# A change to a kernel

A Trainium2 kernel in raw Bass. Each change is traced through the code before it is run; then its result is given, and at the end why.

## The inputs

From the reference program:

~~~python
kernel_name = 'mk_decoder_preln_d1_seqx_r8_65db7a'
~~~

The reference program's inputs, by name, type and shape:

~~~text
x: float32 [16, 64, 512]
ctx_4096: float32 [16, 64, 512]
L0_attn_w_q: float32 [512, 4096]
L0_attn_w_k: float32 [512, 1024]
L0_attn_w_v: float32 [512, 1024]
L0_attn_w_o: float32 [4096, 512]
L0_attn_w_lq: float32 [512, 128]
L0_attn_w_lk: float32 [128, 4096]
L0_attn_w_lv: float32 [512, 4096]
L0_attn_w_lo: float32 [4096, 512]
L0_xattn_Wq: float32 [512, 64]
L0_xattn_Wk: float32 [512, 64]
L0_xattn_Wv: float32 [512, 64]
L0_xattn_Wo: float32 [64, 512]
L0_xattn_bo: float32 [64]
L0_xattn_g: float32 [1, 64, 1]
L0_ffn_w_gate: float32 [1376, 512]
L0_ffn_w_up: float32 [1376, 512]
L0_ffn_w_down: float32 [512, 1376]
L0_ffn_ri_in: int32 [512]
L0_ffn_ri_mid: int32 [1376]
~~~

## The kernel

This version passes the check below. Parts that the changes do not touch are left out, as marked.

~~~python
from contextlib import ExitStack
import numpy as np
import concourse.bass as bass
from concourse import mybir
P = 128
BATCH, SEQ, DM = 16, 64, 512
TOK = BATCH * SEQ
NT = TOK // P
KT = DM // P
HEADS, KVH, HD = 32, 8, 128
GROUP = HEADS // KVH
HB = 2 * GROUP
ITERS = HEADS // HB
SCALE = 1.0 / float(np.sqrt(HD))
WS = 64.0
# ... lines 16 to 21 stand in the diff
F32 = mybir.dt.float32
F16 = mybir.dt.float16
I32 = mybir.dt.int32
C_ID, C_COS, C_SIN, C_MASK, C_ONES, C_PICK, C_IOTA, C_END = 0, 128, 192, 256, 320, 352, 480, 484
# ... lines 26 to 45 left out
class Chain:
    def __init__(self, engine, sem):
        self.engine, self.sem, self.base, self.n = engine, sem, 0, 0
# ... lines 49 to 51 left out
    def mark(self, instruction):
        self.n += 1
        instruction.then_inc(self.sem, 1)
# ... lines 55 to 60 left out
def layernorm_finish(chain, nc, st, mv, rs):
    chain.wait()
    for t in range(NT):
        chain.mark(nc.vector.bn_aggr(mv[:, t, :], st[:, t, :]))
    chain.wait()
    return nc.vector.tensor_scalar(rs[:, :], mv[:, :, 1], EPS, None, ALU.add)
def layernorm_stats(dve, chain, nc, X, st, mv, rs, loaded=None):
    for t in range(NT):
        if loaded:
# ... lines 70 to 76 stand in the diff
        def ps(name, shape, dt=F32):
            return ctx.enter_context(nc.psum_tensor(name, shape, dt))
        ident = const[:, C_ID:C_ID + P]
        cos8 = const[:, C_COS:C_COS + SEQ].unsqueeze(1).to_broadcast([P, BATCH, SEQ])
        mask = const[:, C_MASK:C_MASK + SEQ].unsqueeze(1).to_broadcast([P, 2 * NT, SEQ])
# ... lines 82 to 90 stand in the diff
        kv_raw = sb("kv_raw", [P, 2 * KT, P])
        kv16 = sb("kv16", [P, 2, 2 * KT, P], F16)
# ... lines 93 to 96 left out
        k_raw = sb("k_raw", [P, TOK])
# ... lines 98 to 101 left out
        keys = sb("keys", [P, 4, TOK])
        kT, lkT = keys[:, 0:2, :], keys[:, 2:4, :]
# ... lines 104 to 117 stand in the diff
            return aT[:, hl, kind, 2 * c:2 * c + 2, a, :]
# ... lines 119 to 126 left out
        def batch_columns(t, s):
            c = (t // 2) * 2 * P + s * P + (t % 2) * SEQ
            return slice(c, c + SEQ)
# ... lines 130 to 136 stand in the diff
            return ap.rearrange("p (b n) -> p b n", n=2 * P)
        def wide(bank):
            return bank[:, :, :].rearrange("p (k m) n -> p k (m n)", m=2)
        const_loaded, wlq_loaded = sem("const_loaded"), sem("wlq_loaded")
        w_loaded = [sem("w_loaded0"), sem("w_loaded1")]
        kv_loaded, o_loaded = sem("kv_loaded"), sem("o_loaded")
        dve_own = sem("dve_own")
        var_ready, root_ready, xn_ready = sem("var_ready"), sem("root_ready"), sem("xn_ready")
        xt_psum, xt_hi, xt_lo = sem("xt_psum"), sem("xt_hi"), sem("xt_lo")
        wlq_hi, wlq_lo, lq_psum, lq_hi, lq_lo = (sem(n) for n in ("wlq_hi", "wlq_lo", "lq_psum", "lq_hi", "lq_lo"))
        wt_hi, wt_lo, kv_hi, kv_lo, o_hi, o_lo = (sem(n) for n in ("wt_hi", "wt_lo", "kv_hi", "kv_lo", "o_hi", "o_lo"))
        pj_full, pj_free = sem("pj_full"), sem("pj_free")
        q_roped, lk_roped, k_roped = sem("q_roped"), sem("lk_roped"), sem("k_roped")
        s_full, shifted, exp_done, p_ready = sem("s_full"), sem("shifted"), sem("exp_done"), sem("p_ready")
        t_full, t_free = sem("t_full"), sem("t_free")
# ... lines 152 to 157 stand in the diff
        PJ_PRO = 10
# ... lines 159 to 168 left out
        block = ctx.enter_context(nc.Block())
        @block.sync
        def _(sp):
# ... lines 172 to 188 left out
            def body(it, first, last):
                for h in range(HB):
# ... lines 191 to 195 left out
                    if h % 4 == 0 and not (last and g == 1):
                        sp.wait_ge(kv_hi, it * 2 + g + 1)
                        sp.wait_ge(kv_lo, it * 2 + g + 1)
                        load_kv(it * 2 + g + 1)
                    if h % 4 == 1 and not (first and g == 0):
                        sp.wait_ge(o_lo, 2 * (it * 2 + g))
                        load_o(it * 2 + g)
            body(0, True, False)
# ... lines 204 to 213 stand in the diff
            act.dma_start(const[:, :], const_in[:, 0:C_COMMON]).then_inc(const_loaded, 16)
            act.sem_inc(pj_free, 2)
            act.sem_inc(t_free, 2)
            act.wait_ge(var_ready, 1)
            nc.scalar.activation(rs[:, :], rs[:, :], ACT.Sqrt).then_inc(root_ready, 1)
# ... lines 219 to 259 left out
            def body(it, last):
                for h in range(HB):
# ... lines 262 to 266 left out
                    if more:
# ... lines 268 to 272 left out
                            take_swapped(base, k + c, q_raw, q_swap, c)
# ... lines 274 to 279 stand in the diff
                        act.wait_ge(w_loaded[h % 2], (it * (HB // 2) + h // 2 + 2) * 48)
                        hi_of(w16[:, h % 2, 0], w_raw[:, h % 2]).then_inc(wt_hi, 1)
                    if a == 1 and not (last and g == 1):
                        act.wait_ge(kv_loaded, (it * 2 + g + 2) * 32)
                        hi_of(kv16[:, 0], kv_raw[:, :]).then_inc(kv_hi, 1)
                    if more:
                        take(base, k + 4, lv[:, (h + 1) % 2, 0, 0:4, :], 1 / WS)
                    for kind in range(2):
                        act.wait_ge(t_full, it * T_BODY + 2 * h + kind + 1)
# ... lines 289 to 294 stand in the diff
                    if a == 3:
# ... lines 296 to 304 stand in the diff
            def lo_of(dst, src, hi, scale):
# ... lines 306 to 364 left out
            def x_add(tile, index):
                dve.wait_ge(out_full, index + 1)
                t = token_tile(tile)
                nc.vector.scalar_tensor_tensor(X[:, t, :], OB[tile % 2][:, :], 1 / WS, X[:, t, :],
                                               ALU.mult, ALU.add).then_inc(x_added, 1)
            def o_low(group):
                for part in range(2):
# ... lines 372 to 377 stand in the diff
                    n = it * HB + h
                    g, a = divmod(h, 4)
                    more = not (last and h == HB - 1)
# ... lines 381 to 386 stand in the diff
                        dve.wait_ge(kv_hi, it * 2 + g + 2)
                        lo_of(kv16[:, 1], kv_raw[:, :], kv16[:, 0], WS).then_inc(kv_lo, 1)
# ... lines 389 to 440 left out
                if last:
# ... lines 442 to 452 stand in the diff
        def _(pe):
            PASSES = ((0, 0), (0, 1), (1, 0))
            def project(out, pairs, done=None):
                n, last = 0, None
                for lhs, rhs in pairs:
                    for a, b in PASSES:
                        last = nc.tensor.matmul(out, lhs(a), rhs(b), start=(n == 0), stop=(n == 3 * len(pairs) - 1))
# ... lines 460 to 521 left out
            def out_tile(gp, u):
# ... lines 523 to 528 stand in the diff
                    g, a = divmod(h, 4)
# ... lines 530 to 561 left out
                        out_tile(1 - g, 2 * a + 1)
# ... lines 563 to 568 stand in the diff
                            both = s_sb[:, NT * kind + 2 * j:NT * kind + 2 * j + 2, :]
# ... lines 570 to 575 left out
                    for kind in range(2):
                        pe.wait_ge(p_low, 2 * n + kind + 1)
                        for u in range(NT):
                            j, s = divmod(u, 2)
                            vals = v[:, g % 2] if kind == 0 else lv[:, par]
                            for i, (b, c) in enumerate(PASSES):
                                for r in range(2):
                                    rows = slice(64 * r, 64 * r + 64)
                                    ins = nc.tensor.matmul(AB[2 * kind + r][:, u * SEQ:(u + 1) * SEQ],
                                                           vals[rows, b, u, :],
                                                           pT[rows, c, 4 * kind + j, s * SEQ:(s + 1) * SEQ],
# ... lines 587 to 603 stand in the diff
        def ps(name, shape, dt=F32):
            return stack.enter_context(nc.psum_tensor(name, shape, dt))
        CH = SEQ
        XH, XD = 8, 64
        HID = XH * XD
        JT = HID // P
        NN = DM // P
        ident = const[:, C_ID:C_ID + P]
# ... lines 612 to 614 left out
        st = sb("x_st", [P, NT, 6])
        mv = sb("x_mv", [P, NT, 2])
        rs = sb("x_rs", [P, NT])
# ... lines 618 to 622 left out
        w16 = sb("x_w16", [P, 2, 2, HID], F16)
# ... lines 624 to 648 left out
        TB = [ps(f"x_TB{i}", [P, 4, P]) for i in range(2)]
# ... lines 650 to 657 left out
        block = stack.enter_context(nc.Block())
# ... lines 659 to 772 left out
        def _(pool):
            def norm(n, par, half):
                pool.wait_ge(s["qrec_ready"], n * 2 + half + 1)
                c = slice(2 * half, 2 * half + 2)
                v3 = qs[:, par, c, :].rearrange("p a (h d) -> p (a h) d", d=XD)
                r3 = qsum[:, par, c, :].rearrange("p a h -> p (a h)").unsqueeze(2).to_broadcast([P, 2 * XH, XD])
                nc.gpsimd.tensor_tensor(v3, v3, r3, ALU.mult).then_inc(s["q_normed"], 1)
# ... lines 780 to 792 left out
            for i in range(4):
                norm(1 + i // 2, 1 - i // 2, i % 2)
# ... lines 795 to 809 stand in the diff
            dve.sem_inc(s["q_free"], 2)
# ... lines 811 to 931 left out
        def _(pe):
# ... lines 933 to 1044 left out
                broadcast(t)
# ... lines 1046 to 1303 stand in the diff
    own.link(nc.vector.tensor_scalar(m.bitcast(I32), y.bitcast(I32), EXPONENT, None, ALU.bitwise_and))
# ... lines 1305 to 1309 left out
def feed_forward_phase(nc, X, st, mv, rs, const, const_in, space, w16, wd16, ri_in, out, sem):
    with ExitStack() as stack:
        def sb(name, shape, dt=F32):
            return stack.enter_context(nc.sbuf_tensor(name, shape, dt))
        def ps(name, shape, dt=F32):
            return stack.enter_context(nc.psum_tensor(name, shape, dt))
        ident = const[:, C_ID:C_ID + P]
        NB = DM // QB16
# ... lines 1318 to 1332 left out
        amax = sb("f_amax", [P, NB])
        scale = sb("f_scale", [P, NB])
        rec = sb("f_rec", [P, NB])
# ... lines 1336 to 1357 left out
        TB = [ps(f"f_TB{i}", [P, 4, P]) for i in range(3)]
# ... lines 1359 to 1365 left out
        block = stack.enter_context(nc.Block())
        @block.sync
        def _(sp):
            sp.dma_start(ri_raw[:, :], ri_in.rearrange("(o n) -> o n", o=1).to_broadcast([P, DM])).then_inc(s["idx"], 16)
            sp.dma_start(iota[:, :], const_in[:, C_IOTA:C_IOTA + KT]).then_inc(s["const"], 16)
            with sp.Fori(0, NT) as t:
                sp.wait_ge(s["y_read"], t + 1)
                sp.dma_start(out[bass.ts(t, P), :], X[:, bass.ds(t, 1), :].rearrange("p o n -> p (o n)"))\
                    .then_inc(s["y_stored"], 16)
            sp.wait_ge(s["y_stored"], 16 * NT)
        @block.gpsimd
        def _(pool):
            nc.gpsimd.memset(m_shift[:, :], -M_FLOOR).then_inc(s["shift_ready"], 1)
            pool.wait_ge(s["gmax_ready"], 1)
            nc.gpsimd.partition_all_reduce(gall[:, :], g1[:, :], P, RMAX).then_inc(s["gall_ready"], 1)
            own = Chain(pool, s["pool_own"])
            for t in range(NT):
                pool.wait_ge(s["mt_ready"], t + 1)
                own.link(nc.gpsimd.tensor_tensor(xq[:, :], xq[:, :], mm[:, 0, 0:DM], ALU.add))
                own.link(nc.gpsimd.tensor_tensor(xq[:, :], xq[:, :], mm[:, 0, 0:DM], ALU.subtract))
                nc.gpsimd.tensor_tensor(blocks(xq[:, :]), blocks(xq[:, :]), spread(scale[:, :], P, NB), ALU.mult)\
                    .then_inc(s["xq_rounded"], 1)
            pool.wait_ge(s["hmax_ready"], 1)
            nc.gpsimd.partition_all_reduce(hall[:, :], h1[:, :], P, RMAX).then_inc(s["hall_ready"], 1)
# ... lines 1390 to 1399 left out
            def high(t):
                act.wait_ge(s["at_full"], t + 1)
                copy(A16[:, 0, :, bass.ts(t, P)], TB[0][:, :, :]).then_inc(s["a_hi"], 1)
            def body(t, last):
                for c in range(NC):
                    if c == NC - 1 and not last:
                        high(t + 1)
                    act.wait_ge(s["gu_full"], t * NC + c + 1)
                    nc.scalar.activation(th[:, c % 2, :], GA[c % 2][:, 0:CW], ACT.Tanh, scale=0.5 / WS)\
                        .then_inc(s["th_ready"], 1)
# ... lines 1410 to 1451 left out
            def scales(dst_s, dst_r, amax_, floor_):
                own.link(nc.vector.tensor_scalar(dst_s, amax_, 1 / FP8_MAX, floor_, ALU.mult, ALU.max))
                own.link(nc.vector.reciprocal(dst_r, dst_s))
# ... lines 1455 to 1499 left out
            def largest(t, c):
                dve.wait_ge(s["gu_free"], t * NC + c + 3)
                hb = H[:, bass.ds(t, 1), (c - 1) * CW:(c + 1) * CW].rearrange("p o (b e) -> p (o b) e", e=QB16)
                nc.vector.tensor_reduce(row(hmax[:, bass.ds(t, 1), (c - 1) * CW // QB16:(c + 1) * CW // QB16]),
                                        hb, AX.X, ALU.max, apply_absolute_value=True).then_inc(s["max_ready"], 1)
# ... lines 1505 to 1581 left out
        def _(pe):
# ... lines 1583 to 1590 left out
            def gather(t):
                pe.wait_ge(s["xt_ready"], t + 1)
                if t >= 2:
                    pe.wait_ge(s["xp_read"], t - 1)
                for k in range(KT):
                    ins = nc.tensor.matmul(GA[t % 2][:, :], xT[t][:, k, :], hot[:, k, :],
                                           start=(k == 0), stop=(k == KT - 1))
                ins.then_inc(s["xp_full"], 1)
# ... lines 1599 to 1643 left out
            for t in range(NT):
# ... lines 1645 to 1674 stand in the diff
    from concourse.bass_utils import run_bass_kernel_spmd
    nc = bacc.Bacc("TRN2", target_bir_lowering=False, num_devices=1)
    arrays, args = {}, []
    def give(name, a):
# ... lines 1679 to 1684 stand in the diff
    give("ctxT", np.asarray(inputs["ctx_4096"]).transpose(0, 2, 1))
    for n in ("w_q", "w_k", "w_v", "w_o", "w_lq", "w_lk", "w_lv", "w_lo"):
        give(n, np.asarray(inputs["L0_attn_" + n]))
# ... lines 1688 to 1695 stand in the diff
    give("ri_in_cols", ri_in.reshape(KT, P).T)
    give("ri_mid_cols", ri_mid[:whole].reshape(FT - 1, P).T)
    give("ri_mid_last", ri_mid[whole:].reshape(FF - whole, 1))
    args.append(nc.dram_tensor("out", (TOK, DM), F32, kind="ExternalOutput").ap())
# ... lines 1700 to 1702 left out
~~~

## The check

Each version is built for the chip and then run in the instruction-level simulator with its race detector on. The run must end, and the outputs must be finite and agree with the reference within bounds. A version can fail by a data race, a semaphore race, a deadlock, NaN or inf, wrong values, a read of memory that it has not written, or a refusal by the build. The simulator fills memory that was never written with NaN and refuses most reads of bytes that still belong to an earlier tile.

## Change 1, to the kernel above

~~~diff
--- before.py
+++ after.py
@@ -16,6 +16,11 @@
 PS = 1024.0
 EPS = 1e-5
 HALF = 512
+FF = 1376
+FT = -(-FF // P)
+QB16 = 16
+TINY = 1e-8
+ROUND = 1.5 * 2.0 ** 23
 ALU = mybir.AluOpType
 ACT = mybir.ActivationFunctionType
 AX = mybir.AxisListType
@@ -70,7 +75,37 @@
             dve.wait_ge(loaded[t], 16)
         chain.mark(layernorm_tile(nc, X, st, t))
     return layernorm_finish(chain, nc, st, mv, rs)
-def attention_phase(nc, X, const, const_in, x_loaded, x_in, w_q, w_k, w_v, w_o, w_lq, w_lk, w_lv, w_lo, sem):
+def rows_of(i):
+    return min(P, FF - i * P)
+def blocks(ap):
+    return ap.rearrange("p (b e) -> p b e", e=QB16)
+def spread(scales, parts, n):
+    return scales.unsqueeze(2).to_broadcast([parts, n, QB16])
+class Pair:
+    ROWS = FT
+    COUNT = FT + 6
+    def __init__(self, p):
+        self.down = p >= FT
+        if self.down:
+            self.c, self.o = (p - FT) // 2, 2 * ((p - FT) % 2)
+            self.tiles = range(4 * self.c, min(4 * self.c + 4, FT))
+            self.n, self.w = P, min(DM, FF - DM * self.c)
+        else:
+            self.i, self.tiles = p, range(KT)
+            self.n, self.w = rows_of(p), DM
+        self.loads = 2 * len(self.tiles)
+        self.parts = [slice(0, 2)] if self.w == DM else [slice(0, 1), slice(1, 2)]
+    def columns(self, buf, u):
+        return buf[0:self.n, u, 0:self.w].rearrange("p u (b e) -> p (u b) e", e=QB16)
+    def per_block(self, buf, u):
+        return buf[0:self.n, u, 0:self.w // QB16].rearrange("p u b -> p (u b)")
+    def spread(self, buf, u):
+        per = self.per_block(buf, u)
+        return per.unsqueeze(2).to_broadcast([self.n, (u.stop - u.start) * self.w // QB16, QB16])
+PAIRS = [Pair(p) for p in range(Pair.COUNT)]
+def attention_phase(nc, X, const, const_in, x_loaded, x_in, w_q, w_k, w_v, w_o, w_lq, w_lk, w_lv, w_lo,
+                    idx_in, idx_mid, ri_in_cols, ri_mid_cols, ri_mid_last, wT_blocks, wdT_blocks, scratch, scratch_d,
+                    u_stored, sem):
     with ExitStack() as ctx:
         def sb(name, shape, dt=F32):
             return ctx.enter_context(nc.sbuf_tensor(name, shape, dt))
@@ -82,9 +117,11 @@
         sin8 = const[:, C_SIN:C_SIN + SEQ].unsqueeze(1).to_broadcast([P, BATCH, SEQ])
         XT = sb("XT", [P, 2, KT, TOK], F16)
         LQ = sb("LQ", [P, 2, TOK], F16)
-        st = sb("st", [P, NT, 6])
-        mv = sb("mv", [P, NT, 2])
-        rs = sb("rs", [P, NT])
+        u_scale = sb("u_scale", [P, 2, DM // QB16])
+        u_rec = sb("u_rec", [P, 2, DM // QB16])
+        st = u_scale[:, :, :].rearrange("p u b -> p (u b)")[:, 0:6 * NT].rearrange("p (t s) -> p t s", s=6)
+        mv = u_rec[:, :, :].rearrange("p u b -> p (u b)")[:, 0:2 * NT].rearrange("p (t s) -> p t s", s=2)
+        rs = u_rec[:, :, :].rearrange("p u b -> p (u b)")[:, 2 * NT:3 * NT]
         NW = 2 * KT + 1
         w_raw = sb("w_raw", [P, 2, NW, P])
         w16 = sb("w16", [P, 2, 2, NW, P], F16)
@@ -104,14 +141,17 @@
         v = sb("v", [P, 2, 2, NT, HD], F16)
         lv = sb("lv", [P, 2, 2, NT, HD], F16)
         s_sb = sb("s_sb", [P, 2 * NT, SEQ])
-        rmax = sb("rmax", [P, 2 * NT])
-        rsum = sb("rsum", [P, 2 * NT])
+        rmax = k_raw[:, 0:2 * NT]
+        rsum = rmax
         pT_words = sb("pT", [P, NT, P])
         pT = pT_words[:, :, :].bitcast(F16).rearrange("p (l t) (m n) -> p l (t m) n", l=2, m=2)
         xn = s_sb[:, :, :].rearrange("p a b -> p (a b)").rearrange("p (a b) -> p a b", a=2)
         wlq_raw = pT_words[:, 0:4, :]
         wlq = pT_words[:, 4:8, :].bitcast(F16).rearrange("p a (b c) -> p (a b) c", c=P).rearrange("p (a b) c -> p a b c", a=2)
         aT = sb("aT", [P, 2, 2, GROUP, GROUP, 2 * P], F16)
+        unit_in = sb("unit_in", [P, 2, KT, P])
+        unit_w = unit_in[:, :, :, :].rearrange("p u k n -> p u (k n)")
+        unit16 = sb("unit16", [P, 2, 2, DM], F16)
         def head_slots(hl, kind, gp, a, c):
             if gp == 0:
                 return aT[:, hl, kind, a, 2 * c:2 * c + 2, :]
@@ -130,7 +170,9 @@
         PJ = [ps(f"PJ{i}", [P, HALF]) for i in range(2)]
         S = ps("S", [P, 2 * NT, SEQ])
         S_flat = S[:, :, :].rearrange("p a b -> p (a b)")
-        TB = [ps(f"TB{i}", [P, 4, P]) for i in range(2)]
+        TBS = ps("TB", [P, 2, 4, P])
+        TB = [TBS[:, i] for i in range(2)]
+        TBW = TBS[:, :, :, :].rearrange("p u k n -> p u (k n)")
         OB = [ps(f"OB{i}", [P, HALF]) for i in range(2)]
         AB = [OB[0][:, :], OB[1][:, :], S_flat[:, 0:HALF], S_flat[:, HALF:]]
         def pairs(ap):
@@ -152,6 +194,9 @@
         b_full, a_hi, a_lo = sem("b_full"), sem("a_hi"), sem("a_lo")
         out_full, x_added = sem("out_full"), sem("x_added")
         p_low, value_low = sem("p_low"), sem("value_low")
+        idx_loaded, u_in, u_full, u_copied = sem("idx_loaded"), sem("u_in"), sem("u_full"), sem("u_copied")
+        u_max, u_scaled, rec_ready, u_ratio = sem("u_max"), sem("u_scaled"), sem("u_rec_ready"), sem("u_ratio")
+        u_round, u_whole, u_quant, u_hi, u_lo = (sem(n) for n in ("u_round", "u_whole", "u_quant", "u_hi", "u_lo"))
         def pj_base(h):
             return 6 * h + (4 if h > 3 else 0)
         PJ_BODY, T_BODY = 6 * HB + 8, 2 * HB
@@ -204,10 +249,73 @@
             with sp.Fori(1, ITERS - 1) as it:
                 body(it, False, False)
             body(ITERS - 1, False, True)
+        @block.gpsimd
+        def _(pool):
+            pool.dma_start(idx_in[:, :], ri_in_cols).then_inc(idx_loaded, 16)
+            pool.dma_start(idx_mid[:, 0:FT - 1], ri_mid_cols).then_inc(idx_loaded, 16)
+            pool.dma_start(idx_mid[0:rows_of(FT - 1), FT - 1:FT], ri_mid_last).then_inc(idx_loaded, 16)
+            pool.wait_ge(idx_loaded, 48)
+            def gather(p):
+                d = PAIRS[p]
+                if p >= 1:
+                    pool.wait_ge(u_lo, p)
+                for u in range(2):
+                    for k, i in enumerate(d.tiles):
+                        if d.down:
+                            n = rows_of(i)
+                            out, idx, table = unit_in[0:n, u, k, :], idx_mid[0:n, i:i + 1], wdT_blocks[d.o + u]
+                        else:
+                            out, idx, table = unit_in[:, u, k, 0:d.n], idx_in[:, i:i + 1], wT_blocks[u][d.i]
+                        pool.indirect_dma_start(out=out, out_offset=None, in_=table[:, :],
+                                                in_offset=bass.IndirectOffsetOnAxis(ap=idx, axis=0)).then_inc(u_in, 16)
+            def store(p):
+                d = PAIRS[p]
+                pool.wait_ge(u_lo, p + 1)
+                for u in range(2):
+                    if d.down:
+                        r = slice((d.o + u) * P, (d.o + u + 1) * P)
+                        pool.dma_start(scratch_d[r, :, DM * d.c:DM * d.c + d.w], unit16[:, u, :, 0:d.w]).then_inc(u_stored, 16)
+                    else:
+                        r = slice(d.i * P, d.i * P + d.n)
+                        pool.dma_start(scratch[u][r, :], unit16[0:d.n, u].rearrange("p a k -> p (a k)")).then_inc(u_stored, 16)
+            gather(0)
+            for p, d in enumerate(PAIRS):
+                pool.wait_ge(rec_ready, p + 1)
+                pool.wait_ge(u_copied, p + 1)
+                for u in d.parts:
+                    ins = nc.gpsimd.tensor_tensor(d.columns(unit_w, u), d.columns(unit_w, u), d.spread(u_rec, u), ALU.mult)
+                ins.then_inc(u_ratio, 1)
+                pool.wait_ge(u_whole, p + 1)
+                for u in d.parts:
+                    ins = nc.gpsimd.tensor_tensor(d.columns(unit_w, u), d.columns(unit_w, u), d.spread(u_scale, u), ALU.mult)
+                ins.then_inc(u_quant, 1)
+                pool.wait_ge(u_hi, p + 1)
+                nc.gpsimd.tensor_tensor(unit16[0:d.n, :, 1, 0:d.w], unit_w[0:d.n, :, 0:d.w], unit16[0:d.n, :, 0, 0:d.w],
+                                        ALU.subtract).then_inc(u_lo, 1)
+                store(p)
+                if p + 1 < len(PAIRS):
+                    gather(p + 1)
         @block.scalar
         def _(act):
             def hi_of(dst, src, scale=WS):
                 return nc.scalar.activation(dst, src, ACT.Copy, scale=scale)
+            def unit_copy(p):
+                d = PAIRS[p]
+                act.wait_ge(u_full, p + 1)
+                hi_of(unit_w[0:d.n, :, 0:d.w], TBW[0:d.n, :, 0:d.w], 1.0).then_inc(u_copied, 1)
+            def unit_round(p):
+                d = PAIRS[p]
+                w = unit_w[0:d.n, :, 0:d.w]
+                act.wait_ge(u_ratio, p + 1)
+                nc.scalar.activation(w, w, ACT.Copy, scale=WS, bias=ROUND).then_inc(u_round, 1)
+                act.wait_ge(u_round, p + 1)
+                nc.scalar.activation(w, w, ACT.Copy, scale=1.0, bias=-ROUND).then_inc(u_whole, 1)
+            def unit_high(p):
+                d = PAIRS[p]
+                act.wait_ge(u_quant, p + 1)
+                if p >= 1:
+                    act.wait_ge(u_stored, 32 * p)
+                hi_of(unit16[0:d.n, :, 0, 0:d.w], unit_w[0:d.n, :, 0:d.w], 1.0).then_inc(u_hi, 1)
             def split_head(par):
                 act.wait_ge(w_loaded[par], 48)
                 hi_of(w16[:, par, 0], w_raw[:, par]).then_inc(wt_hi, 1)
@@ -274,6 +382,8 @@
                         act.wait_ge(lk_roped, n + 1)
                         for c in range(2):
                             take_swapped(base, k + 2 + c, lk_raw, lk_swap, c)
+                    if n % 2:
+                        unit_copy(n // 2)
                     act.wait_ge(shifted, n + 1)
                     nc.scalar.activation(s_sb[:, :, :], s_sb[:, :, :], ACT.Exp, scale=SCALE).then_inc(exp_done, 1)
                     if not (last and h >= HB - 2):
@@ -289,6 +399,8 @@
                         hi_of(pT[:, 0, 4 * kind:4 * kind + 4, :], TB[kind][:, :, :], PS).then_inc(t_free, 1)
                     if more:
                         take(base, k + 5, lv[:, (h + 1) % 2, 0, 4:8, :], 1 / WS)
+                    if n % 2:
+                        unit_round(n // 2)
                     for j in range(4):
                         act.wait_ge(b_full, n * 4 + j + 1)
                         hi_of(head_slots(0, j // 2, g, a, j % 2), pairs(AB[j]), 1 / PS).then_inc(a_hi, 1)
@@ -296,9 +408,13 @@
                         act.wait_ge(o_loaded, (it * 2 + g + 1) * 32)
                         for part in range(2):
                             hi_of(o16[:, 0, part * GROUP:(part + 1) * GROUP], o_raw[:, part]).then_inc(o_hi, 1)
-            with act.Fori(0, ITERS - 1) as it:
-                body(it, False)
-            body(ITERS - 1, True)
+                    if n % 2:
+                        unit_high(n // 2)
+            for it in range(ITERS):
+                body(it, it == ITERS - 1)
+            unit_copy(HEADS // 2)
+            unit_round(HEADS // 2)
+            unit_high(HEADS // 2)
         @block.vector
         def _(dve):
             own = Chain(dve, dve_own)
@@ -372,6 +488,21 @@
                     c = slice(part * GROUP, (part + 1) * GROUP)
                     dve.wait_ge(o_hi, 2 * group + part + 1)
                     lo_of(o16[:, 1, c], o_raw[:, part], o16[:, 0, c], WS).then_inc(o_lo, 1)
+            def unit_scales(p):
+                d = PAIRS[p]
+                dve.wait_ge(u_full, p + 1)
+                for u in d.parts:
+                    ins = nc.vector.tensor_reduce(d.per_block(u_rec, u), d.columns(TBW, u), AX.X, ALU.max,
+                                                  apply_absolute_value=True)
+                ins.then_inc(u_max, 1)
+                dve.wait_ge(u_max, p + 1)
+                if p >= 1:
+                    dve.wait_ge(u_quant, p)
+                nb = slice(0, d.w // QB16)
+                nc.vector.tensor_scalar(u_scale[0:d.n, :, nb], u_rec[0:d.n, :, nb], WS / 7.0, WS * TINY,
+                                        ALU.mult, ALU.max).then_inc(u_scaled, 1)
+                dve.wait_ge(u_scaled, p + 1)
+                nc.vector.reciprocal(u_rec[0:d.n, :, nb], u_scale[0:d.n, :, nb]).then_inc(rec_ready, 1)
             def body(it, first, last):
                 own.enter(PRO, it, D_BODY)
                 for h in range(HB):
@@ -381,6 +512,8 @@
                     out = not (first and g == 0)
                     k = pj_base(h)
                     base = it * PJ_BODY + PJ_PRO + 2
+                    if n % 2:
+                        unit_scales(n // 2)
                     if a == 0 and out:
                         o_low(it * 2 + g - 1)
                     if a == 2 and not (last and g == 1):
@@ -442,11 +575,10 @@
                     assert own.n == D_BODY - 6, (own.n, D_BODY)
                 else:
                     assert own.n == D_BODY, (own.n, D_BODY)
-            body(0, True, False)
-            with dve.Fori(1, ITERS - 1) as it:
-                body(it, False, False)
-            body(ITERS - 1, False, True)
+            for it in range(ITERS):
+                body(it, it == 0, it == ITERS - 1)
             o_low(2 * ITERS - 1)
+            unit_scales(HEADS // 2)
             for t in range(NT):
                 x_add(t, out_before(ITERS, 0) + t)
         @block.tensor
@@ -523,6 +655,17 @@
                 project(OB[u % 2][:, :], [
                     (lambda hl, i=i: tile_slot(hl, i[0], gp, i[1], u),
                      lambda b, i=i: o16[:, b, i[0] * GROUP + i[1], :]) for i in ORDER]).then_inc(out_full, 1)
+            def unit_transposes(p):
+                d = PAIRS[p]
+                pe.wait_ge(u_in, 16 * sum(q.loads for q in PAIRS[:p + 1]))
+                for u in range(2):
+                    for k, i in enumerate(d.tiles):
+                        if d.down:
+                            n = rows_of(i)
+                            ins = nc.tensor.transpose(TB[u][:, k, 0:n], unit_in[0:n, u, k, :], ident[0:n, 0:n])
+                        else:
+                            ins = nc.tensor.transpose(TB[u][0:d.n, k, :], unit_in[:, u, k, 0:d.n], ident)
+                ins.then_inc(u_full, 1)
             def body(it, first, last):
                 for h in range(HB):
                     n = it * HB + h
@@ -563,6 +706,9 @@
                     if more:
                         lv_step(base, k + 4, 1 - par, 0)
                     pe.wait_ge(p_ready, n + 1)
+                    if n % 2:
+                        pe.wait_ge(u_copied, n // 2 + 1)
+                        pe.wait_ge(u_max, n // 2 + 1)
                     for kind in range(2):
                         pe.wait_ge(t_free, it * T_BODY + 2 * h + kind + 1)
                         for j in range(4):
@@ -587,17 +733,17 @@
                                                            start=(i == 0), stop=(i == 2))
                                     if u == NT - 1 and i == 2:
                                         ins.then_inc(b_full, 1)
-            body(0, True, False)
-            with pe.Fori(1, ITERS - 1) as it:
-                body(it, False, False)
-            body(ITERS - 1, False, True)
+                    if n % 2 == 0 or n == HEADS - 1:
+                        unit_transposes((n + 1) // 2)
+            for it in range(ITERS):
+                body(it, it == 0, it == ITERS - 1)
             pe.wait_ge(a_lo, HEADS * 4)
             pe.wait_ge(o_lo, 4 * ITERS)
             for t in range(NT):
                 if t >= 2:
                     pe.wait_ge(x_added, out_before(ITERS, 0) + t - 1)
                 out_tile(1, t)
-def cross_phase(nc, X, const, const_in, early, ctx_loaded, ctx_in, ctxT_in, WqT, WkT, Wv, WoT, bo, gain, sem):
+def cross_phase(nc, X, const, const_in, gather_rows, ctx_loaded, ctx_in, ctxT_in, WqT, WkT, Wv, WoT, bo, gain, sem):
     with ExitStack() as stack:
         def sb(name, shape, dt=F32):
             return stack.enter_context(nc.sbuf_tensor(name, shape, dt))
@@ -795,15 +941,10 @@
                 pool.wait_ge(s["q_normed"], 3 + i)
                 for n in range(3 * i + 4, 3 * i + 7):
                     context_low(n)
-            def body(it, last):
-                for par in range(2):
-                    if not (last and par == 1):
-                        norm(it * 2 + par + 1, 1 - par, 0)
-                        norm(it * 2 + par + 1, 1 - par, 1)
-            with pool.Fori(1, NT - 1) as it:
-                body(it, False)
-            body(NT - 1, True)
-            early(pool)
+            for n in range(3, BATCH):
+                norm(n, n % 2, 0)
+                norm(n, n % 2, 1)
+                gather_rows(pool, range(2 * (n - 3), min(2 * (n - 2), 2 * FT)))
         @block.vector
         def _(dve):
             own = Chain(dve, s["own"])
@@ -1046,258 +1187,82 @@
             squares(NT - 1)
             for t in range(4, NT):
                 broadcast(t)
-FF = 1376
-FT = -(-FF // P)
-QB16 = 16
 SPLIT = 128
 FP8_MAX = 448.0
 GSCALE = 448.0 * 6.0
-TINY = 1e-8
-ROUND = 1.5 * 2.0 ** 23
 R4 = 1.5 * 2.0 ** 20
 EXPONENT = 0x7F800000
 RMAX = bass.bass_isa.ReduceOp.max
-def rows_of(i):
-    return min(P, FF - i * P)
-def blocks(ap):
-    return ap.rearrange("p (b e) -> p b e", e=QB16)
-def spread(scales, parts, n):
-    return scales.unsqueeze(2).to_broadcast([parts, n, QB16])
-def start_gathers(pool, gathered, idx_in, idx_mid, idx_loaded, g_in, wT, ri_in_cols, ri_mid_cols, ri_mid_last):
-    pool.dma_start(idx_in[:, :], ri_in_cols).then_inc(idx_loaded, 16)
-    pool.dma_start(idx_mid[:, 0:FT - 1], ri_mid_cols).then_inc(idx_loaded, 16)
-    pool.dma_start(idx_mid[0:rows_of(FT - 1), FT - 1:FT], ri_mid_last).then_inc(idx_loaded, 16)
-    pool.wait_ge(idx_loaded, 48)
-    for m in range(2):
-        for k in range(KT):
-            pool.indirect_dma_start(
-                out=gathered[:, m, k * FF:(k + 1) * FF], out_offset=None, in_=wT[m][:, :],
-                in_offset=bass.IndirectOffsetOnAxis(ap=idx_in[:, k:k + 1], axis=0)).then_inc(g_in[m], 16)
-def weight_phase(nc, X, st, mv, rs, const, w16, wd16, gathered, idx_mid, g_in, wdT, scratch, sem):
+def weight_phase(nc, X, st, mv, rs, const, w16, wd16, halves, g_mid, scratch_d, sem):
     with ExitStack() as stack:
         def sb(name, shape, dt=F32):
             return stack.enter_context(nc.sbuf_tensor(name, shape, dt))
         def ps(name, shape, dt=F32):
             return stack.enter_context(nc.psum_tensor(name, shape, dt))
-        MID = 6
-        RING = 3
+        NB = 8
         ident = const[:, C_ID:C_ID + P]
         ident16 = sb("p_ident16", [P, P], F16)
-        halves = [gathered[:, m, :].bitcast(F16).rearrange("p (i a k) -> p i a k", i=FT, a=2) for m in range(2)]
-        down = sb("p_down", [P, FT, DM])
+        BB = [ps(f"p_BB{i}", [P, 2, KT, P], F16) for i in range(NB)]
+        var_ready, root_ready, own_sem, id_ready = sem("p_var_ready"), sem("p_root_ready"), sem("p_own"), sem("p_id_ready")
+        b_full, b_act, b_dve, down_loaded = sem("p_b_full"), sem("p_b_act"), sem("p_b_dve"), sem("p_down_loaded")
         down16 = sb("p_down16", [P, 2, KT, FF], F16)
-        amax = sb("p_amax", [P, 2, 32])
-        scale = sb("p_scale", [P, RING, 32])
-        rec = sb("p_rec", [P, 2, 32])
-        ratio = sb("p_ratio", [P, RING, DM])
-        quant = sb("p_quant", [P, RING, DM])
-        rows16 = sb("p_rows16", [P, 4, 2, DM], F16)
-        AB = [ps(f"p_AB{i}", [P, DM]) for i in range(4)]
-        BB = [ps(f"p_BB{i}", [P, 2, KT, P], F16) for i in range(4)]
-        g_down, var_ready, root_ready = sem("p_g_down"), sem("p_var_ready"), sem("p_root_ready")
-        stored = [[sem(f"p_stored{m}{r}") for r in range(4)] for m in range(2)]
-        g_mid = [[sem(f"p_g_mid{m}{part}") for part in range(2)] for m in range(2)]
-        a_full, a_read, rounded, q_ready, own_sem = (sem("p_a_full"), sem("p_a_read"), sem("p_rounded"),
-                                                     sem("p_q_ready"), sem("p_own"))
-        hi_ready, lo_ready, id_ready = sem("p_hi_ready"), sem("p_lo_ready"), sem("p_id_ready")
-        b_full, b_act, b_dve = sem("p_b_full"), sem("p_b_act"), sem("p_b_dve")
-        ROWS = [(m, i) for m in range(2) for i in range(FT)]
-        DOWN = [(o, c) for c in range(3) for o in range(KT)]
-        NR, NQ = len(ROWS), len(ROWS) + len(DOWN)
-        BACK = ([(0, i) for i in range(FT)] + [(2, i) for i in range(8)] + [(1, i) for i in range(MID)] +
-                [(2, i) for i in range(8, FT)] + [(1, i) for i in range(MID, FT)])
-        BACK_FROM = NR + 5
-        def back_after(j):
-            if j < BACK_FROM:
-                return range(0)
-            return range(2 * (j - BACK_FROM), 2 * (j - BACK_FROM) + 2)
-        TAIL = range(back_after(NQ - 1).stop, len(BACK))
-        def shape_of(j):
-            if j < NR:
-                n = rows_of(ROWS[j][1])
-                return n, DM, [rows16[0:n, j % 4, a, :] for a in range(2)]
-            o, c = DOWN[j - NR]
-            w = min(512, FF - 512 * c)
-            return P, w, [down16[:, a, o, 512 * c:512 * c + w] for a in range(2)]
-        def stores_before(m, r, j):
-            return len([1 for q in range(min(j, NR)) if ROWS[q][0] == m and q % 4 == r])
+        BACK = [(m, i) for m in range(2) for i in range(FT)] + [(2, i) for i in range(FT)]
         def back_banks(b):
             m, i = BACK[b]
             n = rows_of(i)
             if m < 2:
-                return BB[b % 4][:, :, :, 0:n], w16[:, m, :, :, i * P:i * P + n]
-            return (BB[b % 4][0:n].rearrange("p a k c -> p a (k c)"), wd16[0:n, :, i, :])
+                return BB[b % NB][:, :, :, 0:n], w16[:, m, :, :, i * P:i * P + n]
+            return (BB[b % NB][0:n].rearrange("p a k c -> p a (k c)"), wd16[0:n, :, i, :])
         block = stack.enter_context(nc.Block())
-        @block.gpsimd
-        def _(pool):
-            for i in range(FT):
-                n = rows_of(i)
-                pool.indirect_dma_start(
-                    out=down[0:n, i, :], out_offset=None, in_=wdT[:, :],
-                    in_offset=bass.IndirectOffsetOnAxis(ap=idx_mid[0:n, i:i + 1], axis=0)).then_inc(g_down, 16)
-            def gather_halves(m, i):
-                if i == 0:
-                    for r in range(4):
-                        pool.wait_ge(stored[m][r], 16 * stores_before(m, r, NR))
-                    pool.wait_ge(a_full, (m + 1) * FT)
-                n = rows_of(i)
-                pool.indirect_dma_start(
-                    out=halves[m][0:n, i].rearrange("p a k -> p (a k)"), out_offset=None, in_=scratch[m][:, :],
-                    in_offset=bass.IndirectOffsetOnAxis(ap=idx_mid[0:n, i:i + 1], axis=0)).then_inc(g_mid[m][i // MID], 16)
-            for j in range(NQ):
-                n, w, dst = shape_of(j)
-                pool.wait_ge(hi_ready, j + 1)
-                nc.gpsimd.tensor_tensor(dst[1], quant[0:n, j % RING, 0:w], dst[0], ALU.subtract).then_inc(lo_ready, 1)
-                if FT + 2 <= j < 2 * FT + 2:
-                    gather_halves(0, j - FT - 2)
-                elif NR + 2 <= j < NQ:
-                    gather_halves(1, j - NR - 2)
-            gather_halves(1, FT - 1)
         @block.sync
         def _(sp):
-            for j, (m, i) in enumerate(ROWS):
-                n = rows_of(i)
-                sp.wait_ge(lo_ready, j + 1)
-                sp.dma_start(scratch[m][i * P:i * P + n, :], rows16[0:n, j % 4].rearrange("p a k -> p (a k)"))\
-                    .then_inc(stored[m][j % 4], 16)
+            for o in range(KT):
+                sp.dma_start(down16[:, :, o, :], scratch_d[o * P:(o + 1) * P, :, :]).then_inc(down_loaded, 16)
         @block.tensor
         def _(pe):
-            def back(b):
-                m, i = BACK[b]
+            pe.wait_ge(id_ready, 1)
+            for b, (m, i) in enumerate(BACK):
                 n = rows_of(i)
-                if b == 0:
-                    pe.wait_ge(id_ready, 1)
                 if m < 2:
-                    pe.wait_ge(g_mid[m][i // MID], 16 * (MID if i < MID else FT - MID))
-                if m == 2:
-                    pe.wait_ge(lo_ready, NR + KT * (i // 4 + 1))
-                if b >= 4:
-                    pe.wait_ge(b_dve if b % 2 else b_act, (b - 4) // 2 + 1)
+                    pe.wait_ge(g_mid[m], 16 * FT)
+                else:
+                    pe.wait_ge(down_loaded, 16 * KT)
+                if b >= NB:
+                    pe.wait_ge(b_dve if b % 2 else b_act, (b - NB) // 2 + 1)
                 for a in range(2):
                     for k in range(KT):
                         if m < 2:
-                            ins = nc.tensor.transpose(BB[b % 4][:, a, k, 0:n], halves[m][0:n, i, a, k * P:(k + 1) * P],
+                            ins = nc.tensor.transpose(BB[b % NB][:, a, k, 0:n], halves[m][0:n, i, a, k * P:(k + 1) * P],
                                                       ident16[0:n, 0:n])
                         else:
-                            ins = nc.tensor.transpose(BB[b % 4][0:n, a, k, :], down16[:, a, k, i * P:i * P + n],
+                            ins = nc.tensor.transpose(BB[b % NB][0:n, a, k, :], down16[:, a, k, i * P:i * P + n],
                                                       ident16[:, :])
                 ins.then_inc(b_full, 1)
-            for j in range(NQ):
-                if j >= 4:
-                    pe.wait_ge(a_read, j - 3)
-                if j < NR:
-                    m, i = ROWS[j]
-                    n = rows_of(i)
-                    pe.wait_ge(g_in[m], 16 * KT)
-                    for k in range(KT):
-                        ins = nc.tensor.transpose(AB[j % 4][0:n, k * P:(k + 1) * P],
-                                                  gathered[:, m, k * FF + i * P:k * FF + i * P + n], ident)
-                else:
-                    o, c = DOWN[j - NR]
-                    pe.wait_ge(g_down, 16 * FT)
-                    for i in range(4 * c, min(4 * c + 4, FT)):
-                        n = rows_of(i)
-                        ins = nc.tensor.transpose(AB[j % 4][:, (i - 4 * c) * P:(i - 4 * c) * P + n],
-                                                  down[0:n, i, o * P:(o + 1) * P], ident[0:n, 0:n])
-                ins.then_inc(a_full, 1)
-                for b in back_after(j):
-                    back(b)
-            for b in TAIL:
-                back(b)
         @block.scalar
         def _(act):
             nc.scalar.activation(ident16[:, :], ident, ACT.Copy).then_inc(id_ready, 1)
-            def high(j):
-                n, w, dst = shape_of(j)
-                act.wait_ge(q_ready, j + 1)
-                if 4 <= j < NR + 4 and j < NR:
-                    m = ROWS[j - 4][0]
-                    act.wait_ge(stored[m][j % 4], 16 * stores_before(m, j % 4, j - 3))
-                nc.scalar.activation(dst[0], quant[0:n, j % RING, 0:w], ACT.Copy).then_inc(hi_ready, 1)
-            def back(b):
-                if b % 2 == 0:
-                    bank, dst = back_banks(b)
-                    act.wait_ge(b_full, b + 1)
-                    nc.scalar.activation(dst, bank, ACT.Copy).then_inc(b_act, 1)
-            for j in range(NQ):
-                n, w, dst = shape_of(j)
-                act.wait_ge(a_read, j + 1)
-                r = ratio[0:n, j % RING, 0:w]
-                nc.scalar.activation(r, r, ACT.Copy, scale=WS, bias=ROUND).then_inc(rounded, 1)
-                if j >= 1:
-                    high(j - 1)
-                for b in back_after(j):
-                    back(b)
-            high(NQ - 1)
-            for b in TAIL:
-                back(b)
-            act.wait_ge(var_ready, 1)
-            nc.scalar.activation(rs[:, :], rs[:, :], ACT.Sqrt).then_inc(root_ready, 1)
+            for b in range(0, len(BACK), 2):
+                bank, dst = back_banks(b)
+                act.wait_ge(b_full, b + 1)
+                nc.scalar.activation(dst, bank, ACT.Copy).then_inc(b_act, 1)
+                if b == 12:
+                    act.wait_ge(var_ready, 1)
+                    nc.scalar.activation(rs[:, :], rs[:, :], ACT.Sqrt).then_inc(root_ready, 1)
         @block.vector
         def _(dve):
             own = Chain(dve, own_sem)
-            def largest(j):
-                n, w, dst = shape_of(j)
-                dve.wait_ge(a_full, j + 1)
-                own.mark(nc.vector.tensor_reduce(amax[0:n, j % 2, 0:w // QB16], blocks(AB[j % 4][0:n, 0:w]), AX.X,
-                                                 ALU.max, apply_absolute_value=True))
-            def scales(j):
-                n, w, dst = shape_of(j)
-                nb = w // QB16
-                dve.wait_ge(own_sem, 3 * j + 1)
-                own.mark(nc.vector.tensor_scalar(scale[0:n, j % RING, 0:nb], amax[0:n, j % 2, 0:nb], WS / 7.0,
-                                                 WS * TINY, ALU.mult, ALU.max))
-            def reciprocals(j):
-                n, w, dst = shape_of(j)
-                nb = w // QB16
-                dve.wait_ge(own_sem, 3 * j + 2)
-                own.mark(nc.vector.reciprocal(rec[0:n, j % 2, 0:nb], scale[0:n, j % RING, 0:nb]))
-            def ratios(j):
-                n, w, dst = shape_of(j)
-                nb = w // QB16
-                dve.wait_ge(own_sem, 3 * j + 3)
-                nc.vector.tensor_tensor(blocks(ratio[0:n, j % RING, 0:w]), blocks(AB[j % 4][0:n, 0:w]),
-                                        spread(rec[0:n, j % 2, 0:nb], n, nb), ALU.mult).then_inc(a_read, 1)
-            def products(j):
-                n, w, dst = shape_of(j)
-                nb = w // QB16
-                dve.wait_ge(rounded, j + 1)
-                if j >= RING:
-                    dve.wait_ge(lo_ready, j - RING + 1)
-                nc.vector.scalar_tensor_tensor(blocks(quant[0:n, j % RING, 0:w]), blocks(ratio[0:n, j % RING, 0:w]),
-                                               ROUND, spread(scale[0:n, j % RING, 0:nb], n, nb),
-                                               ALU.subtract, ALU.mult).then_inc(q_ready, 1)
-            def back(b):
-                if b % 2:
-                    bank, dst = back_banks(b)
-                    dve.wait_ge(b_full, b + 1)
-                    nc.vector.tensor_copy(dst, bank).then_inc(b_dve, 1)
-            for j in range(NQ + 2):
-                if j < NQ:
-                    largest(j)
-                if 1 <= j <= NQ:
-                    if j >= 4:
-                        dve.wait_ge(q_ready, j - 3)
-                    ratios(j - 1)
-                if j < NQ:
-                    if j >= 3:
-                        dve.wait_ge(q_ready, j - 2)
-                    scales(j)
-                if j >= 2:
-                    products(j - 2)
-                if j < NQ:
-                    if j >= 2:
-                        dve.wait_ge(a_read, j - 1)
-                    reciprocals(j)
-                    for b in back_after(j):
-                        back(b)
             tiles = list(range(NT))
-            for b in TAIL:
-                back(b)
-                if b % 2 and tiles:
+            for b in range(1, len(BACK), 2):
+                while tiles and b < 10:
                     own.mark(layernorm_tile(nc, X, st, tiles.pop(0)))
-            assert not tiles
-            layernorm_finish(own, nc, st, mv, rs).then_inc(var_ready, 1)
+                    if len(tiles) % 2 == 0:
+                        break
+                bank, dst = back_banks(b)
+                dve.wait_ge(b_full, b + 1)
+                nc.vector.tensor_copy(dst, bank).then_inc(b_dve, 1)
+                if b == 9:
+                    assert not tiles
+                    layernorm_finish(own, nc, st, mv, rs).then_inc(var_ready, 1)
             dve.wait_ge(root_ready, 1)
             own.link(nc.vector.reciprocal(rs[:, :], rs[:, :]))
 def round_fp8(nc, own, y, m):
@@ -1645,30 +1610,39 @@
                 transpose_hidden(t)
                 down_product(t, t == 0)
 def decoder_layer(nc, const_in, x_in, ctx_in, ctxT_in, w_q, w_k, w_v, w_o, w_lq, w_lk, w_lv, w_lo,
-                  x_WqT, x_WkT, x_Wv, x_WoT, x_bo, x_g, w_gateT, w_upT, w_downT, ri_in, ri_in_cols, ri_mid_cols, ri_mid_last, out):
+                  x_WqT, x_WkT, x_Wv, x_WoT, x_bo, x_g, wT_blocks, wdT_blocks, ri_in, ri_in_cols, ri_mid_cols, ri_mid_last, out):
     scratch = [nc.dram_tensor(f"scratch{m}", (FF, 2 * DM), F16, kind="Internal").ap() for m in range(2)]
+    scratch_d = nc.dram_tensor("scratch_d", (DM, 2, FF), F16, kind="Internal").ap()
     with ExitStack() as ctx:
         def sem(name):
             return ctx.enter_context(nc.semaphore(name))
         tile_loaded = [sem(f"tile_loaded{t}") for t in range(NT)]
         X = ctx.enter_context(nc.sbuf_tensor("X", [P, NT, DM], F32))
         const = ctx.enter_context(nc.sbuf_tensor("const", [P, C_COMMON], F32))
-        attention_phase(nc, X, const, const_in, tile_loaded, x_in, w_q, w_k, w_v, w_o, w_lq, w_lk, w_lv, w_lo, sem)
         idx_in = ctx.enter_context(nc.sbuf_tensor("p_idx_in", [P, KT], I32))
         idx_mid = ctx.enter_context(nc.sbuf_tensor("p_idx_mid", [P, FT], I32))
+        u_stored = sem("u_stored")
+        attention_phase(nc, X, const, const_in, tile_loaded, x_in, w_q, w_k, w_v, w_o, w_lq, w_lk, w_lv, w_lo,
+                        idx_in, idx_mid, ri_in_cols, ri_mid_cols, ri_mid_last, wT_blocks, wdT_blocks, scratch, scratch_d,
+                        u_stored, sem)
         gathered = ctx.enter_context(nc.sbuf_tensor("p_gathered", [P, 2, FT * DM], F32))
-        idx_loaded, g_in = sem("p_idx_loaded"), [sem("p_g_in0"), sem("p_g_in1")]
-        def early(pool):
-            start_gathers(pool, gathered, idx_in, idx_mid, idx_loaded, g_in, (w_gateT, w_upT),
-                          ri_in_cols, ri_mid_cols, ri_mid_last)
-        cross_phase(nc, X, const, const_in, early, tile_loaded, ctx_in, ctxT_in, x_WqT, x_WkT, x_Wv, x_WoT,
+        halves = [gathered[:, m, :].bitcast(F16).rearrange("p (i a k) -> p i a k", i=FT, a=2) for m in range(2)]
+        g_mid = [sem("p_g_mid0"), sem("p_g_mid1")]
+        def gather_rows(pool, which):
+            pool.wait_ge(u_stored, 32 * len(PAIRS))
+            for m, i in (divmod(j, FT) for j in which):
+                n = rows_of(i)
+                pool.indirect_dma_start(
+                    out=halves[m][0:n, i].rearrange("p a k -> p (a k)"), out_offset=None, in_=scratch[m][:, :],
+                    in_offset=bass.IndirectOffsetOnAxis(ap=idx_mid[0:n, i:i + 1], axis=0)).then_inc(g_mid[m], 16)
+        cross_phase(nc, X, const, const_in, gather_rows, tile_loaded, ctx_in, ctxT_in, x_WqT, x_WkT, x_Wv, x_WoT,
                     x_bo, x_g, sem)
         st = ctx.enter_context(nc.sbuf_tensor("f_st", [P, NT, 6], F32))
         mv = ctx.enter_context(nc.sbuf_tensor("f_mv", [P, NT, 2], F32))
         rs = ctx.enter_context(nc.sbuf_tensor("f_rs", [P, NT], F32))
         w16 = ctx.enter_context(nc.sbuf_tensor("w16_ffn", [P, 2, 2, KT, FF], F16))
         wd16 = ctx.enter_context(nc.sbuf_tensor("wd16_ffn", [P, 2, FT, DM], F16))
-        weight_phase(nc, X, st, mv, rs, const, w16, wd16, gathered, idx_mid, g_in, w_downT, scratch, sem)
+        weight_phase(nc, X, st, mv, rs, const, w16, wd16, halves, g_mid, scratch_d, sem)
         feed_forward_phase(nc, X, st, mv, rs, const, const_in, gathered[:, :, :], w16, wd16, ri_in, out, sem)
 def kernel(**inputs):
     import concourse.bacc as bacc
@@ -1679,6 +1653,13 @@
         a = np.ascontiguousarray(a)
         arrays[name] = a
         args.append(nc.dram_tensor(name, a.shape, mybir.dt.from_np(a.dtype), kind="ExternalInput").ap())
+    def give_blocks(name, a, width):
+        first = len(args)
+        for i in range(0, a.shape[1], width):
+            give(f"{name}_{i // width}", a[:, i:i + width])
+        blocks = args[first:]
+        del args[first:]
+        return blocks
     give("shape_constants", shape_constants())
     give("x", np.asarray(inputs["x"]).reshape(TOK, DM))
     give("ctx", np.asarray(inputs["ctx_4096"]).reshape(TOK, DM))
@@ -1688,8 +1669,8 @@
     for n, flip in (("Wq", True), ("Wk", True), ("Wv", False), ("Wo", True), ("bo", False), ("g", False)):
         a = np.asarray(inputs["L0_xattn_" + n])
         give("x_" + n, a.T if flip else a)
-    for n in ("w_gate", "w_up", "w_down"):
-        give(n, np.asarray(inputs["L0_ffn_" + n]).T)
+    args.append([give_blocks(n, np.asarray(inputs["L0_ffn_" + n]).T, P) for n in ("w_gate", "w_up")])
+    args.append(give_blocks("w_down", np.asarray(inputs["L0_ffn_w_down"]).T, P))
     ri_in, ri_mid = np.asarray(inputs["L0_ffn_ri_in"]), np.asarray(inputs["L0_ffn_ri_mid"])
     whole = (FT - 1) * P
     give("ri_in", ri_in)
~~~

### Trace

1. The diff, hunk by hunk.
   - FF, FT=11, QB16, TINY and ROUND move up; `Pair`/`PAIRS` are new.
   - `st`, `mv`, `rs` become views of `u_scale`/`u_rec`.
   - `rmax` and `rsum` become `k_raw[:, 0:16]`.
   - `unit_in`, its view `unit_w`, and `unit16` are new.
   - TB becomes one two-bank `TBS` with the wide view `TBW`.
   - The u_* semaphores are new.
   - Attention gains a gpsimd program (gather, quantise, store).
   - ACT gains unit_copy/round/high, DVE gains unit_scales, and PE gains unit_transposes and two waits. Their loops are unrolled.
   - The cross-phase pool loop is unrolled with `gather_rows`.
   - `weight_phase` shrinks to the back transposes with 8 BB banks.
   - The host side passes column blocks.

2. Pair shapes. p=0..10 are row pairs, with 4 tiles, n=128 (96 at p=10) and w=512. p=11..16 give c=0,0,1,1,2,2 and o=0,2,0,2,0,2. For c=2 the tiles are 8, 9, 10 and w=352=128+128+96, which matches `TB[u][:, k, 0:n]`. `columns` merges u and b because 32 blocks of 16 fill 512. For 352, `parts` splits u into two, so no illegal merge arises. The spread shape is 2*512//16=64, or 22 per part. The shapes agree.

3. Unit schedule. PE issues unit p at n=2p for n=0..30 (p=0..15), and at n=31 issues (31+1)//2=16. ACT and DVE take n//2 at odd n (0..15), then 16 after the loop. That is 17 units on each side, equal to FT+6.

4. TB reuse. Could unit_transposes(0) overwrite P transposes still being read? PE has passed `p_low` 2n+1 and 2n+2, and `lo_of` needs ACT's high half, so both readers are done. At n=1, PE waits `u_copied` 1 and `u_max` 1 before the next transposes into TB. At n=31 the same holds for 16. After the last unit nothing writes TB. This closes.

5. DMA counts. `u_in` grows by 128 for pairs with 8 loads and 96 for c=2. PE waits 16*sum(loads). Gather p+1 starts after `store(p)`, which is behind `u_lo` p+1, which is behind PE's wait for pair p. No later DMA can fill an earlier count. `idx_loaded` waits for all 48. `u_stored` 32*p is waited before store(p) can be issued, so it is exact as well.

6. The unit_in/unit_w overlay. ACT's copy overwrites the gathered data only after `u_full` p+1, when PE has read it. Pool multiplies after `u_copied` and `rec_ready`. ACT rounds after `u_ratio`, with its own `u_round` wait between its two passes. Pool scales after `u_whole`. The high half follows `u_quant` and the low half follows `u_hi`. The next gather waits `u_lo` p. Every hand-over has a wait.

7. u_rec and u_scale. DVE's reduce for p+1 overwrites `u_rec` behind `u_full` p+2, hence behind gather(p+1) and u_lo(p). Pool's reads are finished by then. `u_scale` also has `u_quant`. As layernorm storage, 48 floats of st and 24 of mv/rs fit in 64. The first unit_scales is at n=1, after xn was consumed to build head 0.

8. Deadlock. At n=31, PE needs gather(16), which needs u_lo 16, hence ACT's unit_high(15) at the end of body 31. That needs b_full of n=31, which PE issued earlier. DVE's unit_scales(15) needs u_full 16 from n=30. In turn u_in for p=15 needs unit_high(14) at the end of ACT's n=29. No cycle is found.

9. Numerics. u_scale=max(amax*WS/7, WS*TINY). x*rec*WS+ROUND rounds in one fma, minus ROUND gives the integer, and times u_scale gives the value. This is the removed arithmetic in two passes.

10. Pool legality. Its operands `unit_w`, `u_rec`, `u_scale` and `unit16` are all SBUF. TBW is read only by ACT and DVE. A narrow PSUM write by ACT or DVE does not occur.

11. PSUM banks: PJ 2, S 2, TBS 2 and OB 2 make 8. In weight_phase, 8 BB of 2 KiB also make 8. Could ACT's `unit_copy` and DVE's `tensor_reduce` meet on TBW? Both wait only for `u_full` p+1, and nothing in the printed lines orders them. The Trainium skill's PSUM page says two engines reading the same bank and quadrant at once collide on hardware. Both accesses are reads, so there is no data hazard of bytes. Whether the detector counts read against read is not shown. The suspicion stays open.

12. rmax in k_raw. ACT writes k_raw for the next group and DVE ropes it; rmax lives from the row maximum to the subtraction, and rsum until p_ready. The deciding lines 219-259, 268-272 and 389-440 are left out. The use of `rsum = rmax` itself is sequential, since the sum comes after `exp_done`, which follows `shifted`.

13. The end of attention. store(16) is issued with no wait in that block. `gather_rows` waits 32*17=544 only in the cross phase at n=3. Bytes of `unit16`, allocated last and so probably high in SBUF, could be reused before that. The cross phase's layout and the block's exit behaviour are left out, so no overlap is established. scratch is read after the 544 wait. scratch_d is read by SP a phase later, after pool passed it.

14. Cross pool. The old index it*2+par+1 runs 3..15 with parity 1-par, equal to n%2. The gathers use range(0,2) up to range(20,22), then empty ranges: 22 in all. `g_mid[m]` reaches 176=16*FT.

15. weight_phase. BACK has 33 entries. b=8 waits b_act 1 and b=9 waits b_dve 1, the right former users. Tiles pop 2 at each of b=1,3,5,7, so the assert at b=9 holds. ACT's var_ready wait at b=12 needs DVE's b=9, which needs b_full 10, already issued. SP fills down16 whole, and 16*KT is waited.

16. Host blocks. w_gate.T splits into 11 blocks, the last 96 wide, as `unit_in[..., 0:d.n]` needs. w_down.T splits into 4. The argument order matches the new signature. The SBUF total cannot be formed from the printed lines; new tiles add 8.5 KiB against about 0.4 KiB freed.

17. Weighing. The protocol counts and shapes close. The riskiest new access is ACT's overwrite of unit_in through unit_w, closed by `act.wait_ge(u_full, p + 1)`. Left open are the paired reads of TBW, the k_raw alias and the last store, each leaning to B, with space behind them. None is shown to fail, so a pass is forecast.

Verdict before the run: it passes the check (chance of passing: 66 in 100).

### Result

The version failed with a data race.

~~~text
PsumBankConflict: PSUM bank conflict (core 0): Activation READ(TB) and the earlier DVE READ(TB) both use PSUM bank 4, partitions 0-31, and nothing orders them: the earlier instruction is DVE instruction #76 and engine Activation is only synchronized with DVE instructions through #75.
Prior Instruction I-2576 : DVE TensorReduce wait:S[u_full]>=1 out=[dt.float32@u_rec_set:[[64, 128], [1, 64]]] in=[dt.float32@TB_set:[[1024, 128], [16, 64], [1, 16]]] op=AluOpType.max axis=AxisListType.X apply_absolute_value=True  update:S[u_max]++1
Current Instruction I-1021 : ACT Activation wait:S[u_full]>=1 out=[dt.float32@unit_in_set:[[1024, 128], [1, 1024]]] in=[dt.float32@TB_set:[[1024, 128], [1, 1024]], 0, 1, 0] func=ActivationFunctionType.Copy  update:S[u_copied]++1
~~~

## Trying a fix

Step 11 of the trace left this open: `unit_copy` (I-1021) and the `tensor_reduce` of `unit_scales` (I-2576, DVE #76) both wait only for `u_full` 1 and read TB in bank 4. The copy must also wait for `u_max`; the reverse wait would deadlock, because ACT's copy in head 3 follows PE steps that wait for DVE's `value_low`, raised there after `unit_scales`.

~~~diff
--- before.py
+++ after.py
@@ -303,4 +303,5 @@
                 d = PAIRS[p]
                 act.wait_ge(u_full, p + 1)
+                act.wait_ge(u_max, p + 1)
                 hi_of(unit_w[0:d.n, :, 0:d.w], TBW[0:d.n, :, 0:d.w], 1.0).then_inc(u_copied, 1)
             def unit_round(p):
~~~

`u_max` p+1 is raised by the last reduce of pair p, so the copy starts after DVE has left TB. The wait adds no cycle: ACT next waits for `shifted` n+1, likely raised later in the same DVE body, and the reduce precedes DVE's `u_quant` wait. Pair 16 needs only DVE's tail. The `k_raw` alias and the unwaited last store remain possible hidden faults, but neither is shown to fail. Chance of passing: 73 in 100.

The patched version passed the check.

The run confirms that waiting for `u_max` orders the two reads of `TBW`; the patched version was not run on a chip. The patch cures the fault; in return, the copy may no longer run before or beside the reduce. The kept `u_full` wait is redundant, since DVE passes it before raising `u_max`. That the reverse wait would deadlock is untested: it rests on left-out lines that raise `value_low`. The place where DVE raises `shifted` is left out too, so only the run, which ended, shows that the added wait does not deadlock.

## Why change 1 failed

The rule is in the Trainium skill's PSUM page: two different engines must not access one bank and quadrant at once, reads against reads included. On a chip, the two reads can return wrong data when they meet in one bank and quadrant at once.

Before the change the readers of TB were likely ordered, since by step 4 DVE's low half needs ACT's high half. PE's later waits on `u_copied` and `u_max` protect both new reads from the next transposes only, not from each other.

The trace in hindsight. Step 11 found the exact pair and then left it open: "Whether the detector counts read against read is not shown." It had just named the collision of two readers, yet its sentence "Both accesses are reads, so there is no data hazard of bytes" is false: the PSUM page gives a ScalarE read with a VectorE read as measured to raise the error on 20 of 20 executes, with mostly wrong data for colliding readers. Step 17 then counted the pair as merely "open" and forecast a pass.

The other doubts, `rmax` in `k_raw` and the last store from `unit16`, are unchanged in the patched version, and its run reported no failure there.

To carry over. When a change gives one PSUM bank and quadrant two readers on different engines, check that a wait, or a chain of waits, orders the readers against each other as well as against the writer. ScalarE and VectorE reads of one bank and quadrant at the same time collide even though neither writes.
